# A change to a kernel

A Trainium2 kernel in Tile for eight cores. Each change is traced through the code before it is run; then its result is given, and at the end why.

## The inputs

From the reference program:

~~~python
kernel_name = 'mk_adj_preln_d2_adj_512_122af1'
def setup_float32(seed: int = 0):
    np.random.seed(seed)
    _w = jnp.asarray
    def _rec_inputs():
        import jax
        import jax.numpy as jnp
        _gk = jax.random.key(0)
        x = -0.0002928 + 1 * jax.random.normal(jax.random.fold_in(_gk, 1), (3327, 512), jnp.float32)
        _a = jax.random.bernoulli(jax.random.fold_in(_gk, 2), 0.00480914, (3327, 3327))
        _a = jnp.logical_or(_a, jnp.swapaxes(_a, -1, -2))
        _a = jnp.logical_or(_a, jnp.eye(3327, dtype=bool))
        _af = _a.astype(jnp.float32)
        _af = _af * jax.random.uniform(jax.random.fold_in(_gk, 3), (3327, 3327), jnp.float32, 0.05, 5.41998)
        adj = _af
        return x, adj
    x, adj = _rec_inputs()
    def _L0_gnn_setup():
        import jax, jax.numpy as jnp
        import numpy as np
        N = 8192
        D = 512
        key = jax.random.key(0)
        ks = jax.random.split(key, 6)
        s = 1.0 / np.sqrt(D)
        return {'x': jax.random.normal(ks[0], (N, D), jnp.float32), 'spatial_encoding': jax.random.normal(ks[1], (N, N), jnp.float32), 'edge_encoding': jax.random.normal(ks[2], (N, N), jnp.float32), 'Wq': jax.random.normal(ks[3], (D, D), jnp.float32) * s, 'bq': jnp.zeros((D,), jnp.float32), 'Wk': jax.random.normal(ks[4], (D, D), jnp.float32) * s, 'bk': jnp.zeros((D,), jnp.float32), 'Wv': jax.random.normal(ks[5], (D, D), jnp.float32) * s, 'bv': jnp.zeros((D,), jnp.float32)}
    _L0_gnn_all = _L0_gnn_setup()
    _L0_gnn_in = {k: v for k, v in _L0_gnn_all.items() if k in ('Wq', 'bq', 'Wk', 'bk', 'Wv', 'bv', )}
    del _L0_gnn_all
    def _L1_gnn_setup():
        import jax, jax.numpy as jnp
        import numpy as np
        N = 4096
        D_IN = 512
        D_OUT = 512
        key = jax.random.key(0)
        k1, k2, k3 = jax.random.split(key, 3)
        X = jax.random.normal(k1, (N, D_IN), dtype=jnp.float32)
        A = jax.random.uniform(k2, (N, N), dtype=jnp.float32)
        W = jax.random.normal(k3, (D_OUT, D_IN), dtype=jnp.float32) * (1.0 / np.sqrt(D_IN))
        return {'X': X, 'A': A, 'W': W}
    _L1_gnn_all = _L1_gnn_setup()
    _L1_gnn_in = {k: v for k, v in _L1_gnn_all.items() if k in ('W', )}
    del _L1_gnn_all
    return {
        "x": x,
        "adj": adj,
        "L0_gnn_Wq": _L0_gnn_in["Wq"],
        "L0_gnn_bq": _L0_gnn_in["bq"],
        "L0_gnn_Wk": _L0_gnn_in["Wk"],
        "L0_gnn_bk": _L0_gnn_in["bk"],
        "L0_gnn_Wv": _L0_gnn_in["Wv"],
        "L0_gnn_bv": _L0_gnn_in["bv"],
        "L1_gnn_W": _L1_gnn_in["W"],
    }
def setup_inputs():
    return {k: jnp.asarray(v).astype(jnp.bfloat16) for k, v in setup_float32(0).items()}
~~~

## The kernel

This version passes the check below.

~~~python
import concourse.bass as bass
from concourse import mybir
from concourse.masks import make_identity
BF = mybir.dt.bfloat16
F32 = mybir.dt.float32
AF = mybir.ActivationFunctionType
ALU = mybir.AluOpType
AX = mybir.AxisListType
P = 128
N = 3327
D = 512
KD = 4
NT = 26
MI = 416
EPS = 1e-5
GROUP = [list(range(8))]
ISZ = [128, 128, 128, 32]
IOF = [0, 128, 256, 384]
GA = [(0, 256), (256, 160)]
ZI = [[0, 1], [2, 3]]
def input_shard_spec():
    return {}
def jcol(n):
    if n < 24:
        return 128 * (3 * (n % 8) + n // 8)
    return 3072 if n == 24 else 3199
def kk(n):
    return 127 if n == 24 else 128
def kernel(tc, ins, outs):
    nc = tc.nc
    x, adj = ins["x"], ins["adj"]
    out = outs[0]
    scale = 1.0 / (float(D) ** 0.5)
    with (
        tc.sbuf_pool(name="big", bufs=1) as big,
        tc.sbuf_pool(name="cst", bufs=1) as cst,
        tc.sbuf_pool(name="wrk", bufs=2) as wrk,
        tc.psum_pool(name="ps", bufs=8) as ps,
        tc.manual_schedule(),
    ):
        def psum(shape, dt=F32):
            return ps.tile(shape, dt, tag="ps", name="pst")
        wq = cst.tile([P, KD, D], BF, name="wq", tag="W0")
        nc.sync.dma_start(out=wq[:], in_=ins["L0_gnn_Wq"][:, :].rearrange("(k p) d -> p k d", p=P))
        ident = cst.tile([P, P], BF, name="ident")
        make_identity(nc, ident[:])
        pid = nc.partition_id()
        xo = cst.tile([P, 4, D], BF, name="xo")
        nc.scalar.dma_start(out=xo[:, 0, :], in_=x[bass.ds(pid * 384, 128), :])
        nc.scalar.preload_act_table_set("natural_log_exp_and_others")
        wks = cst.tile([P, KD, 64], BF, name="wks", tag="WK")
        nc.sync.dma_start(out=wks[:], in_=ins["L0_gnn_Wk"][:, bass.ds(pid * 64, 64)].rearrange("(k p) d -> p k d", p=P))
        bq = cst.tile([P, KD], BF, name="bq")
        nc.sync.dma_start(out=bq[:], in_=ins["L0_gnn_bq"][:].rearrange("(k p) -> p k", p=P))
        nc.sync.dma_start(out=xo[:, 1:3, :], in_=x[bass.ds(pid * 384 + 128, 256), :].rearrange("(t p) d -> p t d", p=P))
        nc.sync.dma_start(out=xo[0:16, 3, :], in_=x[bass.ds(pid * 16 + 3072, 16), :])
        nc.sync.dma_start(out=xo[16:32, 3, :], in_=x[bass.ds(pid * 16 + 3199, 16), :])
        an = big.tile([P, 4, N], BF, name="an", tag="B")
        ccs = [(0, 768), (768, 768), (1536, 768), (2304, 1023)]
        def adjload(ci):
            c0, cw = ccs[ci]
            a = nc.sync.dma_start(
                out=an[:, 0:3, c0:c0 + cw],
                in_=adj[bass.ds(pid * 384, 384), c0:c0 + cw].rearrange("(t p) d -> p t d", p=P),
            )
            return a
        def adjload_rem():
            a = nc.sync.dma_start(out=an[0:16, 3, :], in_=adj[bass.ds(pid * 16 + 3072, 16), :])
            nc.sync.dma_start(out=an[16:32, 3, :], in_=adj[bass.ds(pid * 16 + 3199, 16), :])
            return a
        adjload(0)
        ones = cst.tile([P, 1], BF, name="ones")
        nc.vector.memset(ones[:], 1.0)
        onef = cst.tile([P, 1], F32, name="onef")
        nc.vector.memset(onef[:], 1.0)
        epst = cst.tile([P, 1], F32, name="epst")
        nc.vector.memset(epst[:], EPS)
        class LN:
            def __init__(self, src, n, dst):
                self.src, self.n, self.dst = src, n, dst
                self.st = wrk.tile([P, 6], F32, name="st", bufs=4)
                self.mv = wrk.tile([P, 2], F32, name="mv", bufs=4)
                self.rs = wrk.tile([P, 1], F32, name="rs", bufs=4)
                self.nb = wrk.tile([P, 1], F32, name="nb", bufs=4)
            def S(self):
                n = self.n
                nc.vector.bn_stats(out=self.st[:n], in_=self.src)
                nc.vector.bn_aggr(out=self.mv[:n], in_=self.st[:n])
            def R(self):
                n = self.n
                nc.scalar.activation(out=self.rs[:n], in_=self.mv[:n, 1:2], func=AF.Ln, bias=epst[:n])
                nc.scalar.activation(out=self.rs[:n], in_=self.rs[:n], func=AF.Exp, scale=-0.5)
            def N(self):
                n = self.n
                nc.vector.scalar_tensor_tensor(out=self.nb[:n], in0=self.mv[:n, 0:1], scalar=-1.0, in1=self.rs[:n], op0=ALU.mult, op1=ALU.mult)
                nc.scalar.activation(out=self.dst, in_=self.src, func=AF.Relu, scale=self.rs[:n], bias=self.nb[:n])
        ho = cst.tile([P, 4, D], BF, name="ho", tag="HO")
        hto = cst.tile([P, 3, KD, P], BF, name="hto", tag="W3")
        htor = cst.tile([P, KD, 32], BF, name="htor")
        hts = [big.tile([P, 8, D], BF, name=f"ht{s}", tag=f"A{s}") for s in range(3)]
        has = [big.tile([P, 8, D], BF, name=f"ha{s}", tag=f"H{s}") for s in range(3)]
        hr = big.tile([P, 2, D], BF, name="hr", tag="R0")
        at = big.tile([P, NT, MI], BF, name="at")
        gs = cst.tile([P, KD, D], BF, name="gs", tag="GS")
        gown = cst.tile([P, 320], BF, name="gown", tag="GO")
        nc.gpsimd.memset(gown[:], 0.0)
        gall = big.tile([P, 8, 320], BF, name="gall", tag="W1")
        crow = cst.tile([1, D], BF, name="crow")
        cb = cst.tile([P, KD], F32, name="cb")
        qts = [cst.tile([P, KD, w], BF, name=f"qt{g}", tag=f"Q{g}") for g, (_, w) in enumerate(GA)]
        sst = big.tile([P, NT, MI], F32, name="sst", tag="C")
        hrt = big.tile([P, 2, KD, P], BF, name="hrt", tag="R1")
        htcopy = []
        def hT_own(t):
            n = ISZ[t]
            pt = psum([P, KD, P], BF)
            for k in range(KD):
                nc.tensor.transpose(pt[:, k, :n], ho[:n, t, k * P:(k + 1) * P], ident[:n, :n])
            dst = hto[:, t] if t < 3 else htor[:]
            htcopy.append(nc.vector.tensor_copy(out=dst, in_=pt[:, :, :n]))
        def G():
            pg = psum([P, KD, 64])
            for m in range(KD):
                for k in range(KD):
                    nc.tensor.matmul(pg[:, m, :], lhsT=wq[:, k, m * P:(m + 1) * P], rhs=wks[:, k, :], start=(k == 0), stop=(k == KD - 1))
            pc = psum([1, 64])
            for k in range(KD):
                nc.tensor.matmul(pc[:], lhsT=bq[:, k:k + 1], rhs=wks[:, k, :], start=(k == 0), stop=(k == KD - 1))
            return pg, pc
        def gcopy(pg, pc):
            nc.vector.tensor_copy(out=gown[:, 0:256], in_=pg[:].rearrange("p a b -> p (a b)"))
            nc.vector.tensor_copy(out=gown[0:1, 256:320], in_=pc[:])
        def Gin():
            nc.vector.tensor_copy(out=gs[:].rearrange("p k (r f) -> p k r f", r=8), in_=gall[:, :, 0:256].rearrange("p r (k f) -> p k r f", k=KD))
        def Cin():
            nc.vector.tensor_copy(out=crow[:].rearrange("p (r f) -> p r f", r=8), in_=gall[0:1, :, 256:320])
        def cvec():
            pc = psum([P, KD])
            for m in range(KD):
                nc.tensor.matmul(pc[:, m:m + 1], lhsT=crow[:, m * P:(m + 1) * P], rhs=ones[0:1, :], start=True, stop=True)
            nc.vector.tensor_scalar(out=cb[:], in0=pc[:], scalar1=scale, scalar2=None, op0=ALU.mult)
        def qp(g, then=lambda: None):
            for m in range(KD):
                pq = psum([P, GA[g][1]])
                for k in range(KD):
                    w = gs[:, k, m * P:(m + 1) * P]
                    if g == 0:
                        nc.tensor.matmul(pq[:].rearrange("p (t i) -> p t i", t=2), lhsT=w, rhs=hto[:, 0:2, k, :], start=(k == 0), stop=(k == KD - 1))
                    else:
                        nc.tensor.matmul(pq[:, 0:P], lhsT=w, rhs=hto[:, 2, k, :], start=(k == 0), stop=(k == KD - 1))
                if g == 1:
                    for k in range(KD):
                        nc.tensor.matmul(pq[:, P:P + 32], lhsT=gs[:, k, m * P:(m + 1) * P], rhs=htor[:, k, :], start=(k == 0), stop=(k == KD - 1))
                if m == 0:
                    then()
                nc.scalar.activation(out=qts[g][:, m, :], in_=pq[:], func=AF.Identity, scale=scale, bias=cb[:, m:m + 1])
        def adjT(n, eng, defer=False):
            pa = psum([P, 2, 384], BF)
            for u in range(2):
                c0 = jcol(n + u)
                for i in range(3):
                    nc.tensor.transpose(pa[:, u, IOF[i]:IOF[i] + P], an[:, i, c0:c0 + P], ident[:])
            def copy():
                if eng == "a":
                    nc.scalar.copy(out=at[:, n:n + 2, 0:384], in_=pa[:])
                else:
                    nc.vector.tensor_copy(out=at[:, n:n + 2, 0:384], in_=pa[:])
            if defer:
                return copy
            copy()
        def adjT_rem():
            pa = psum([P, NT, 32], BF)
            for n in range(NT):
                c0 = jcol(n)
                nc.tensor.transpose(pa[:, n, :], an[:32, 3, c0:c0 + P], ident[:32, :32])
            nc.vector.tensor_copy(out=at[:, :, 384:416], in_=pa[:])
        def hT(n, k):
            if n < 24:
                return hts[n // 8][:, n % 8, k * P:(k + 1) * P]
            return hrt[:, n - 24, k, :]
        mxs = [cst.tile([P, 2, 256], BF, name="mx0"), cst.tile([P, 3, 160], BF, name="mx1")]
        def scores(g, n0, cnt):
            g0, w = GA[g]
            pS = psum([P, cnt, w])
            for u in range(cnt):
                for k in range(KD):
                    nc.tensor.matmul(pS[:, u, :], lhsT=hT(n0 + u, k), rhs=qts[g][:, k, :], start=(k == 0), stop=(k == KD - 1))
            dst = sst[:, n0:n0 + cnt, g0:g0 + w]
            nc.vector.scalar_tensor_tensor(out=dst, in0=at[:, n0:n0 + cnt, g0:g0 + w], scalar=2.0, in1=pS[:], op0=ALU.mult, op1=ALU.add)
            cp = nc.scalar.copy
            if n0 == 0:
                cp(out=mxs[g][:], in_=dst)
            else:
                sb = wrk.tile([P, cnt, w], BF, name="sb", tag="sb", bufs=3)
                cp(out=sb[:], in_=dst)
                flush_max(g)
                pend[g].append((cnt, sb))
        pend = [[], []]
        def flush_max(g):
            while pend[g]:
                cnt, sb = pend[g].pop()
                nc.vector.tensor_tensor(out=mxs[g][:, :cnt], in0=mxs[g][:, :cnt], in1=sb[:], op=ALU.max)
        mcs = cst.tile([P, 4], BF, name="mcs")
        mb = cst.tile([P, 1, MI], F32, name="mb", tag="MB")
        mbs = [mb[:, :, g0:g0 + w] for g0, w in GA]
        def max_f(g):
            flush_max(g)
            m = mxs[g]
            nc.vector.tensor_tensor(out=m[:, 0, :], in0=m[:, 0, :], in1=m[:, 1, :], op=ALU.max)
            if g == 1:
                nc.vector.tensor_tensor(out=m[:, 0, :], in0=m[:, 0, :], in1=m[:, 2, :], op=ALU.max)
        def max_t(g):
            w = GA[g][1]
            m = mxs[g]
            pm = psum([P, 2, P], BF)
            for q, i in enumerate(ZI[g]):
                z = ISZ[i]
                nc.tensor.transpose(pm[:z, q, :], m[:, 0, q * P:q * P + z], ident[:])
            if g == 0:
                nc.vector.reduce_max(out=mcs[:, 0:2], in_=pm[:], axis=AX.X)
            else:
                nc.vector.reduce_max(out=mcs[:, 2:3], in_=pm[:, 0, :], axis=AX.X)
                nc.vector.reduce_max(out=mcs[:32, 3:4], in_=pm[:32, 1, :], axis=AX.X)
        def max_b(g):
            pb = psum([P, GA[g][1]])
            for q, i in enumerate(ZI[g]):
                z = ISZ[i]
                nc.tensor.matmul(pb[:, q * P:q * P + z], lhsT=mcs[:z, i:i + 1].to_broadcast([z, P]), rhs=ident[:z, :z], start=True, stop=True)
            nc.scalar.copy(out=mbs[g][:, 0, :], in_=pb[:])
        pT = big.tile([P, NT, MI], BF, name="pT", tag="B")
        def expo(g, n0, cnt, eng=nc.vector):
            g0, w = GA[g]
            dd = wrk.tile([P, 2, 256], F32, name="dd", tag="dd", bufs=4)
            dv = dd[:].rearrange("p a b -> p (a b)")[:, :cnt * w].rearrange("p (a b) -> p a b", a=cnt)
            eng.tensor_tensor(out=dv, in0=sst[:, n0:n0 + cnt, g0:g0 + w], in1=mbs[g].to_broadcast([P, cnt, w]), op=ALU.subtract)
            nc.scalar.activation(out=pT[:, n0:n0 + cnt, g0:g0 + w], in_=dv, func=AF.Exp)
        SUB = [nc.vector, nc.gpsimd]
        GB = [(n, min(3, NT - n)) for n in range(0, NT, 3)]
        with tc.collective(replica_groups=GROUP, sems=8, shared_outs=[gall[:]] + [h[:] for h in hts] + [h[:] for h in has] + [hr[:]]) as cc:
            pw = psum([P, P])
            def warm(c):
                for _ in range(c):
                    nc.tensor.matmul(pw[:], lhsT=ident[:], rhs=ident[:], start=True, stop=True)
            warm(32)
            cc_inc = {}
            def send_hT(t):
                cc_inc["t", t] = cc.remote_dma_broadcast_einops(hts[t][:], hto[:, t].rearrange("p k i -> p (k i)"), remote_sem=cc.sems[t], repeat="R p f -> S p R f")
            L = [LN(xo[:ISZ[t], t, :], ISZ[t], ho[:ISZ[t], t, :]) for t in range(4)]
            L[0].S()
            L[0].R()
            L[0].N()
            gcopy(*G())
            gi = cc.remote_dma_broadcast_einops(gall[:], gown[:], remote_sem=cc.sems[7], repeat="R p f -> S p R f")
            L[1].S()
            L[1].R()
            warm(8)
            hT_own(0)
            send_hT(0)
            def after(i, *dmas):
                for d in dmas:
                    tc.add_manual_dep(d.ins, i.ins.name, mybir.DependencyInfo(mybir.DependencyClass.Sync, mybir.DependencyReason.DATA), reason="behind a send")
            after(htcopy[0], adjload(1), adjload(2), adjload(3))
            L[1].N()
            L[2].S()
            L[2].R()
            L[2].N()
            warm(16)
            hT_own(1)
            send_hT(1)
            cc.wait_inc(cc.sems[7], gi, acquire=[gall[:]])
            Gin()
            c0 = adjT(0, "v", True)
            adjT(8, "a")
            c16 = adjT(16, "v", True)
            hT_own(2)
            send_hT(2)
            Cin()
            c0()
            c16()
            after(htcopy[2], adjload_rem())
            qp(0, cvec)
            L[3].S()
            L[3].R()
            L[3].N()
            cc.wait_inc(cc.sems[0], cc_inc["t", 0], acquire=[hts[0][:]])
            scores(0, 0, 2)
            for s in range(3):
                adjT(8 * s + 2, "va"[s % 2])
            hT_own(3)
            ra = cc.remote_dma_broadcast_einops(hr[:, 0, :], ho[0:16, 3, :], remote_sem=cc.sems[6], repeat="R p f -> S (R p) f")
            rb = cc.remote_dma_broadcast_einops(hr[:, 1, :], ho[16:32, 3, :], remote_sem=cc.sems[6], repeat="R p f -> S (R p) f")
            hi = [cc.remote_dma_broadcast_einops(has[s][:], ho[:, s, :], remote_sem=cc.sems[3 + s], repeat="R p f -> S p R f") for s in range(3)]
            for s in range(1, 3):
                cc.wait_inc(cc.sems[s], cc_inc["t", s], acquire=[hts[s][:]])
            cc.wait_inc(cc.sems[6], ra + rb, acquire=[hr[:]])
            for s in range(3):
                cc.wait_inc(cc.sems[3 + s], hi[s], acquire=[has[s][:]])
        for s in range(3):
            adjT(8 * s + 4, "va"[s % 2])
        scores(0, 2, 2)
        qp(1)
        for s in range(3):
            adjT(8 * s + 6, "va"[s % 2])
        scores(0, 4, 2)
        adjT(24, "a")
        for n in range(6, 24, 2):
            if n == 20:
                for u in range(2):
                    pt = psum([P, KD, P], BF)
                    for k in range(KD):
                        nc.tensor.transpose(pt[:, k, :], hr[:, u, k * P:(k + 1) * P], ident[:])
                    nc.vector.tensor_copy(out=hrt[:, u], in_=pt[:])
            scores(0, n, 2)
        scores(0, 24, 2)
        adjT_rem()
        wown = cst.tile([P, D], BF, name="wown", tag="U1")
        nc.sync.dma_start(out=wown[0:64, :], in_=ins["L0_gnn_Wv"][bass.ds(pid * 64, 64), :])
        nc.sync.dma_start(out=wown[64:128, :], in_=ins["L1_gnn_W"][bass.ds(pid * 64, 64), :])
        wto = cst.tile([P, D], BF, name="wto", tag="U0")
        wta = cst.tile([P, 8, D], BF, name="wta", tag="GS")
        bv = cst.tile([P, D], BF, name="bv")
        nc.sync.dma_start(out=bv[:], in_=ins["L0_gnn_bv"][:].partition_broadcast(P))
        dg = cst.tile([P, 4, P], BF, name="dg")
        nc.gpsimd.memset(dg[:], 0.0)
        for t in range(3):
            nc.sync.dma_start(out=dg[:, t, :], in_=adj[bass.ds(pid * 384 + 128 * t, 128), bass.ds(pid * 384 + 128 * t, 128)])
        nc.sync.dma_start(out=dg[0:16, 3, 0:16], in_=adj[bass.ds(pid * 16 + 3072, 16), bass.ds(pid * 16 + 3072, 16)])
        nc.sync.dma_start(out=dg[16:32, 3, 16:32], in_=adj[bass.ds(pid * 16 + 3199, 16), bass.ds(pid * 16 + 3199, 16)])
        def wtrans():
            pw = psum([P, KD, P], BF)
            for k in range(KD):
                nc.tensor.transpose(pw[:, k, :], wown[:, k * P:(k + 1) * P], ident[:])
            nc.scalar.copy(out=wto[:], in_=pw[:].rearrange("p a b -> p (a b)"))
        def wT(which, k):
            return wta[:, :, k * P + which * 64:k * P + which * 64 + 64]
        for q, (n, c) in enumerate(GB):
            if q == 7:
                wtrans()
            scores(1, n, c)
            if q == 1:
                max_f(0)
            if q == 2:
                max_t(0)
            if q == 3:
                max_b(0)
            if q >= 4:
                expo(0, 2 * (q - 4), 2, SUB[q % 2])
        xb = cst.tile([P, 4, D], F32, name="xb")
        x1 = xb
        h1o = cst.tile([P, 4, D], BF, name="h1o", tag="W1")
        rz = cst.tile([P, 4], F32, name="rz")
        h1s = [big.tile([P, 8, D], BF, name=f"h1{s}", tag=f"A{s}") for s in range(3)]
        h1r = big.tile([P, 2, D], BF, name="h1r", tag="R1")
        uts = [cst.tile([P, KD, w], BF, name=f"ut{g}", tag=f"U{g}") for g, (_, w) in enumerate(GA)]
        def rowtile(main, rem, n):
            if n < 24:
                return main[n // 8][:, n % 8, :]
            return rem[:, n - 24, :]
        def prod(acc, main, rem, rhs, g, n, last):
            g0, w = GA[g]
            k_ = kk(n)
            r = rowtile(main, rem, n)
            for d in range(KD):
                nc.tensor.matmul(acc[d][:], lhsT=r[:k_, d * P:(d + 1) * P], rhs=rhs[:k_, n, g0:g0 + w], start=(n == 0), stop=last and n == NT - 1)
        def evac(acc, dst):
            for d in range(KD):
                if d % 2:
                    nc.vector.tensor_copy(out=dst[:, d, :], in_=acc[d][:])
                else:
                    nc.scalar.copy(out=dst[:, d, :], in_=acc[d][:])
        zs = cst.tile([P, MI], F32, name="zs", tag="MB")
        def zred(i):
            o, z = IOF[i], ISZ[i]
            nc.vector.reduce_sum(out=zs[:, o:o + z], in_=pT[:, 0:24, o:o + z].rearrange("p n i -> p i n"), axis=AX.X)
        def zsum(g):
            pz = psum([P, 2])
            for q, i in enumerate(ZI[g]):
                z = ISZ[i]
                nc.tensor.matmul(pz[:z, q:q + 1], lhsT=zs[:, IOF[i]:IOF[i] + z], rhs=onef[:], start=True, stop=False)
                for n in (24, 25):
                    k_ = kk(n)
                    nc.tensor.matmul(pz[:z, q:q + 1], lhsT=pT[:k_, n, IOF[i]:IOF[i] + z], rhs=ones[:k_], start=False, stop=(n == 25))
            for q, i in enumerate(ZI[g]):
                z = ISZ[i]
                nc.vector.reciprocal(out=rz[:z, i:i + 1], in_=pz[:z, q:q + 1])
        def outproj(g, i):
            z = ISZ[i]
            o = IOF[i] - GA[g][0]
            po = psum([P, D])
            for d in range(KD):
                nc.tensor.matmul(po[:z], lhsT=uts[g][:, d, o:o + z], rhs=wT(0, d), start=(d == 0), stop=(d == KD - 1))
            nc.vector.scalar_tensor_tensor(out=x1[:z, i, :], in0=po[:z], scalar=rz[:z, i:i + 1], in1=xb[:z, i, :], op0=ALU.mult, op1=ALU.add)
            l = LN(x1[:z, i, :], z, h1o[:z, i, :])
            l.S()
            l.R()
            return l
        with tc.collective(replica_groups=GROUP, sems=5, shared_outs=[wta[:]] + [h[:] for h in h1s] + [h1r[:]]) as cc:
            def send(dst, src, t):
                return cc.remote_dma_broadcast_einops(dst, src, remote_sem=cc.sems[t], repeat="R p f -> S p R f")
            def sendr(dst, src):
                a = cc.remote_dma_broadcast_einops(dst[:, 0, :], src[0:16, 3, :], remote_sem=cc.sems[3], repeat="R p f -> S (R p) f")
                b = cc.remote_dma_broadcast_einops(dst[:, 1, :], src[16:32, 3, :], remote_sem=cc.sems[3], repeat="R p f -> S (R p) f")
                return a + b
            acc = [psum([P, 256]) for _ in range(KD)]
            wi = send(wta[:], wto[:], 4)
            cc.wait_inc(cc.sems[4], wi, acquire=[wta[:]])
            jobs = [lambda n=n: expo(0, n, 2, SUB[n // 2 % 2]) for n in range(10, NT, 2)]
            for q, (n, c) in enumerate(GB):
                jobs.append(lambda n=n, c=c, q=q: expo(1, n, c, SUB[q % 3 == 2]))
            for n in range(NT):
                if n == 1:
                    max_f(1)
                if n == 5:
                    max_t(1)
                if n == 8:
                    max_b(1)
                if jobs and (n % 2 == 0 or n > 12):
                    jobs.pop(0)()
                prod(acc, has, hr, pT, 0, n, True)
            for j in jobs:
                j()
            zred(0)
            evac(acc, uts[0])
            zred(1)
            zred(2)
            zred(3)
            for i in range(4):
                z = ISZ[i]
                nc.gpsimd.tensor_tensor(out=xb[:z, i, :], in0=xo[:z, i, :], in1=bv[:z], op=ALU.add)
            acc = [psum([P, 160]) for _ in range(KD)]
            for n in range(NT):
                if n == 6:
                    zsum(0)
                if n == 8:
                    l0 = outproj(0, 0)
                    l1 = outproj(0, 1)
                    l0.N()
                    e0 = send(h1s[0][:], h1o[:, 0, :], 0)
                    l1.N()
                    e1 = send(h1s[1][:], h1o[:, 1, :], 1)
                prod(acc, has, hr, pT, 1, n, True)
            evac(acc, uts[1])
            zsum(1)
            l2 = outproj(1, 2)
            l3 = outproj(1, 3)
            l2.N()
            e2 = send(h1s[2][:], h1o[:, 2, :], 2)
            l3.N()
            e3 = sendr(h1r, h1o)
            for s, e in enumerate((e0, e1, e2)):
                cc.wait_inc(cc.sems[s], e, acquire=[h1s[s][:]])
            cc.wait_inc(cc.sems[3], e3, acquire=[h1r[:]])
        dj = cst.tile([P, 4], F32, name="dj")
        dm = wrk.tile([P, 4, P], F32, name="dm", tag="dd", bufs=4)
        nc.vector.tensor_tensor(out=dm[:], in0=dg[:], in1=ident[:].unsqueeze(1).to_broadcast([P, 4, P]), op=ALU.mult)
        nc.vector.reduce_sum(out=dj[:], in_=dm[:], axis=AX.X)
        dsc = cst.tile([P, 4], F32, name="dsc")
        nc.scalar.activation(out=dsc[:], in_=dj[:], func=AF.Ln, bias=1.0)
        nc.scalar.activation(out=dsc[:], in_=dsc[:], func=AF.Exp, scale=-0.5)
        zts = [cst.tile([P, KD, w], BF, name=f"zt{g}", tag=f"Q{g}") for g, (_, w) in enumerate(GA)]
        tpo = cst.tile([P, 4, D], BF, name="tpo", tag="W0")
        tpa = big.tile([P, 3, 8, D], BF, name="tpa", tag="C")
        tps = [tpa[:, s] for s in range(3)]
        tpr = big.tile([P, 2, D], BF, name="tpr", tag="R0")
        def own(acc, g):
            for q, i in enumerate(ZI[g]):
                for d in range(KD):
                    z = ISZ[i]
                    o = IOF[i] - GA[g][0]
                    nc.tensor.matmul(acc[d][:, o:o + z], lhsT=h1o[:z, i, d * P:(d + 1) * P], rhs=ident[:z, :z], start=False, stop=(q == 1))
        def temp(g, i):
            z = ISZ[i]
            o = IOF[i] - GA[g][0]
            po = psum([P, D])
            for d in range(KD):
                nc.tensor.matmul(po[:z], lhsT=zts[g][:, d, o:o + z], rhs=wT(1, d), start=(d == 0), stop=(d == KD - 1))
            nc.scalar.activation(out=tpo[:z, i, :], in_=po[:z], func=AF.Copy, scale=dsc[:z, i:i + 1])
        oo = cst.tile([P, 4, D], BF, name="oo", tag="HO")
        identf = cst.tile([P, P], F32, name="identf", tag="GO")
        make_identity(nc, identf[:])
        def finish(i, src, c0=0, cw=D):
            z = ISZ[i]
            rl = wrk.tile([P, D], F32, name="rl", tag="dd", bufs=4)
            nc.scalar.activation(out=rl[:z, :cw], in_=src, func=AF.Relu, scale=dsc[:z, i:i + 1])
            nc.vector.tensor_tensor(out=oo[:z, i, c0:c0 + cw], in0=rl[:z, :cw], in1=x1[:z, i, c0:c0 + cw], op=ALU.add)
        def second(acc, i, n, c0=0, cw=D):
            k_ = kk(n)
            nc.tensor.matmul(acc[:], lhsT=at[:k_, n, IOF[i]:IOF[i] + P], rhs=rowtile(tps, tpr, n)[:k_, c0:c0 + cw], start=(n == 0), stop=False)
        def second_own(acc, i, c0=0, cw=D):
            nc.tensor.matmul(acc[:], lhsT=ident[:], rhs=tpo[:, i, c0:c0 + cw], start=False, stop=True)
        with tc.collective(replica_groups=GROUP, sems=4, shared_outs=[tpa[:], tpr[:]]) as cc:
            acc = [psum([P, 256]) for _ in range(KD)]
            for n in range(NT):
                prod(acc, h1s, h1r, at, 0, n, False)
            own(acc, 0)
            evac(acc, zts[0])
            acc = [psum([P, 160]) for _ in range(KD)]
            for n in range(NT):
                if n == 4:
                    temp(0, 0)
                    e0 = send(tps[0], tpo[:, 0, :], 0)
                    temp(0, 1)
                    e1 = send(tps[1], tpo[:, 1, :], 1)
                prod(acc, h1s, h1r, at, 1, n, False)
            own(acc, 1)
            evac(acc, zts[1])
            cc.wait_inc(cc.sems[0], e0, acquire=[tps[0]])
            a0 = psum([P, D])
            for n in range(8):
                second(a0, 0, n)
            temp(1, 2)
            e2 = send(tps[2], tpo[:, 2, :], 2)
            temp(1, 3)
            e3 = sendr(tpr, tpo)
            cc.wait_inc(cc.sems[1], e1, acquire=[tps[1]])
            cc.wait_inc(cc.sems[2], e2, acquire=[tps[2]])
            cc.wait_inc(cc.sems[3], e3, acquire=[tpr[:]])
        oa = [big.tile([P, 8, D], BF, name=f"oa{s}", tag=f"H{s}") for s in range(2)]
        ob = [big.tile([P, 8, 256], BF, name=f"ob{s}", tag=f"A{s}") for s in range(2)]
        orr = big.tile([P, 2, D], BF, name="orr", tag="R1")
        ov = out[0:3072, :].rearrange("(r t p) d -> t p r d", t=3, p=P)
        with tc.collective(replica_groups=GROUP, sems=5, shared_outs=[o[:] for o in oa] + [o[:] for o in ob] + [orr[:]]) as cc:
            a1 = psum([P, D])
            for n in range(8, 16):
                second(a0, 0, n)
            for n in range(16):
                second(a1, 1, n)
            for n in range(16, NT):
                second(a0, 0, n)
            second_own(a0, 0)
            finish(0, a0[:])
            f0 = send(oa[0][:], oo[:, 0, :], 0)
            for n in range(16, NT):
                second(a1, 1, n)
            second_own(a1, 1)
            finish(1, a1[:])
            f1 = send(oa[1][:], oo[:, 1, :], 1)
            pr = psum([P, KD, 32])
            for d in range(KD):
                for n in range(NT):
                    k_ = kk(n)
                    nc.tensor.matmul(pr[:, d, :], lhsT=rowtile(tps, tpr, n)[:k_, d * P:(d + 1) * P], rhs=at[:k_, n, 384:416], start=(n == 0), stop=False)
                nc.tensor.matmul(pr[:, d, :], lhsT=tpo[:32, 3, d * P:(d + 1) * P], rhs=ident[:32, :32], start=False, stop=True)
            rT = cst.tile([P, KD, 32], F32, name="rT", tag="WK")
            nc.vector.tensor_copy(out=rT[:], in_=pr[:])
            c0 = psum([P, 256])
            for n in range(NT):
                second(c0, 2, n, 0, 256)
                if n == 8:
                    pq = psum([P, D])
                    for d in range(KD):
                        nc.tensor.transpose(pq[:32, d * P:(d + 1) * P], rT[:, d, :], identf[:])
                    finish(3, pq[:32])
                    f3 = sendr(orr, oo)
            second_own(c0, 2, 0, 256)
            finish(2, c0[:], 0, 256)
            f2 = send(ob[0][:], oo[:, 2, 0:256], 2)
            c1 = psum([P, 256])
            for n in range(NT):
                second(c1, 2, n, 256, 256)
            second_own(c1, 2, 256, 256)
            finish(2, c1[:], 256, 256)
            f4 = send(ob[1][:], oo[:, 2, 256:512], 4)
            cc.wait_inc(cc.sems[0], f0, acquire=[oa[0][:]])
            cc.wait_inc(cc.sems[1], f1, acquire=[oa[1][:]])
            cc.wait_inc(cc.sems[3], f3, acquire=[orr[:]])
            cc.wait_inc(cc.sems[2], f2, acquire=[ob[0][:]])
            cc.wait_inc(cc.sems[4], f4, acquire=[ob[1][:]])
            nc.sync.dma_start(out=ov[0], in_=oa[0][:])
            nc.sync.dma_start(out=ov[1], in_=oa[1][:])
            nc.sync.dma_start(out=out[3072:3200, :], in_=orr[:, 0, :])
            nc.sync.dma_start(out=out[3200:3327, :], in_=orr[1:128, 1, :])
            nc.sync.dma_start(out=ov[2][:, :, 0:256], in_=ob[0][:])
            nc.sync.dma_start(out=ov[2][:, :, 256:512], in_=ob[1][:])
~~~

## The check

Each version is built for the chip and then run in the instruction-level simulator with its race detector on. The run must end, and the outputs must be finite and agree with the reference within bounds. A version can fail by a data race, a semaphore race, a deadlock, NaN or inf, wrong values, a read of memory that it has not written, or a refusal by the build. The simulator fills memory that was never written with NaN and refuses most reads of bytes that still belong to an earlier tile. Tile gives a tile its slot at its first write; tiles of one tag take their slots in the order in which the code first writes them, while other ready work may be reordered; a deadlock over slots is found when the kernel is built.

## Change 1, to the kernel above

~~~diff
--- before.py
+++ after.py
@@ -178,7 +178,7 @@
             if n < 24:
                 return hts[n // 8][:, n % 8, k * P:(k + 1) * P]
             return hrt[:, n - 24, k, :]
-        mxs = [cst.tile([P, 2, 256], BF, name="mx0"), cst.tile([P, 3, 160], BF, name="mx1")]
+        mxs = [cst.tile([P, 2, 256], BF, name="mx0", tag="MX0"), cst.tile([P, 3, 160], BF, name="mx1", tag="MX1")]
         def scores(g, n0, cnt):
             g0, w = GA[g]
             pS = psum([P, cnt, w])
@@ -339,12 +339,12 @@
             scores(1, n, c)
             if q == 1:
                 max_f(0)
-            if q == 2:
+            if q == 3:
                 max_t(0)
-            if q == 3:
+            if q == 4:
                 max_b(0)
-            if q >= 4:
-                expo(0, 2 * (q - 4), 2, SUB[q % 2])
+            if q >= 5:
+                expo(0, 2 * (q - 5), 2, SUB[(q + 1) % 2])
         xb = cst.tile([P, 4, D], F32, name="xb")
         x1 = xb
         h1o = cst.tile([P, 4, D], BF, name="h1o", tag="W1")
@@ -368,15 +368,15 @@
                     nc.vector.tensor_copy(out=dst[:, d, :], in_=acc[d][:])
                 else:
                     nc.scalar.copy(out=dst[:, d, :], in_=acc[d][:])
-        zs = cst.tile([P, MI], F32, name="zs", tag="MB")
+        zss = [cst.tile([P, w], F32, name=f"zs{g}", tag=f"MX{g}") for g, (_, w) in enumerate(GA)]
         def zred(i):
             o, z = IOF[i], ISZ[i]
-            nc.vector.reduce_sum(out=zs[:, o:o + z], in_=pT[:, 0:24, o:o + z].rearrange("p n i -> p i n"), axis=AX.X)
+            nc.vector.reduce_sum(out=zss[i // 2][:, o % 256:o % 256 + z], in_=pT[:, 0:24, o:o + z].rearrange("p n i -> p i n"), axis=AX.X)
         def zsum(g):
             pz = psum([P, 2])
             for q, i in enumerate(ZI[g]):
                 z = ISZ[i]
-                nc.tensor.matmul(pz[:z, q:q + 1], lhsT=zs[:, IOF[i]:IOF[i] + z], rhs=onef[:], start=True, stop=False)
+                nc.tensor.matmul(pz[:z, q:q + 1], lhsT=zss[g][:, q * P:q * P + z], rhs=onef[:], start=True, stop=False)
                 for n in (24, 25):
                     k_ = kk(n)
                     nc.tensor.matmul(pz[:z, q:q + 1], lhsT=pT[:k_, n, IOF[i]:IOF[i] + z], rhs=ones[:k_], start=False, stop=(n == 25))
@@ -404,24 +404,26 @@
             acc = [psum([P, 256]) for _ in range(KD)]
             wi = send(wta[:], wto[:], 4)
             cc.wait_inc(cc.sems[4], wi, acquire=[wta[:]])
-            jobs = [lambda n=n: expo(0, n, 2, SUB[n // 2 % 2]) for n in range(10, NT, 2)]
+            jobs = [lambda n=n: expo(0, n, 2, SUB[n // 2 % 2]) for n in range(8, NT, 2)]
             for q, (n, c) in enumerate(GB):
                 jobs.append(lambda n=n, c=c, q=q: expo(1, n, c, SUB[q % 3 == 2]))
+                if q in (1, 3):
+                    jobs.append(lambda q=q: zred(q // 2))
             for n in range(NT):
                 if n == 1:
                     max_f(1)
-                if n == 5:
+                if n == 7:
                     max_t(1)
-                if n == 8:
+                if n == 10:
                     max_b(1)
                 if jobs and (n % 2 == 0 or n > 12):
                     jobs.pop(0)()
                 prod(acc, has, hr, pT, 0, n, True)
+            while len(jobs) > 5:
+                jobs.pop(0)()
+            evac(acc, uts[0])
             for j in jobs:
                 j()
-            zred(0)
-            evac(acc, uts[0])
-            zred(1)
             zred(2)
             zred(3)
             for i in range(4):
~~~

### Trace

1. The diff, hunk by hunk.
 - `mxs`: the two running-max tiles get tags `MX0` and `MX1` in `cst` (bufs=1).
 - GB loop: `max_t(0)` moves from q=2 to q=3, `max_b(0)` from q=3 to q=4, and `expo(0, ...)` now starts at q=5 with index `2 * (q - 5)` and engine `SUB[(q + 1) % 2]`.
 - `zs` [P,416] F32 on tag `MB` becomes `zss`, F32 tiles of 256 and 160 columns on `MX0` and `MX1`. `zred` and `zsum` are reindexed.
 - Job list: `expo(0)` jobs start at 8, and `zred(0)` and `zred(1)` become jobs. `max_t(1)` and `max_b(1)` move to n=7 and n=10. A `while len(jobs) > 5` loop and `evac` now precede the remaining jobs.
 - No semaphore, send or `wait_inc` is touched.

2. Tag sizes. mx0 is 2·256·2 = 1024 bytes and zs0 is 256·4 = 1024 bytes. mx1 is 3·160·2 = 960 bytes and zs1 is 160·4 = 640 bytes. Neither slot grows, and `MB` now holds only `mb`, 1664 bytes as before. Space is unchanged.

3. Could zs0 take the `MX0` slot while mx0 is still live? The accessors of mx0 are the `cp(out=mxs[g][:], in_=dst)` of `scores(0, 0, 2)`, the flushes, `max_f(0)` at q=1, and the transposes `m[:, 0, q * P:q * P + z]` of `max_t(0)` at q=3. The first write of zs0 is `zred(0)`, in the next collective, after all of those in program order. Tile makes the first write wait for the release, which depends on those readers. The PE transposes of `max_t(0)` need nothing that `zred(0)` makes, so the wait is met.
 For mx1 the last reader is `max_t(1)` at n=7 of the product loop, and the first write of zs1 is `zred(2)`, after that loop. Order within each tag is mx then zs. Closed.

4. Moved q steps. q runs 0..8 (GB has nine groups, the last (24, 2)).
 - q=1: `max_f(0)` flushes the last pending block of group 0 and folds the two slices.
 - q=3: `max_t(0)` fills mcs columns 0 and 1.
 - q=4: `max_b(0)` writes `mbs[0]`.
 - q=5: `expo(0, 0)` reads `mbs[0]`; q=6 gives n=2, q=7 n=4, q=8 n=6.
 Pairs 0..7 are thus done, each after the max. Engines are vector, gpsimd, vector, gpsimd. The gpsimd operands are sst, mb and dd, all in SBUF, so the PSUM ban does not apply.
 Does the delayed first write of `pT` on tag `B` meet `an`? The last read of `an` is in `adjT_rem()`, before the GB loop. Closed.

5. Job count and order. The `expo(0)` jobs are 8,10,...,24: nine. The appended jobs are E1(0), E1(1), zred(0), E1(2), E1(3), zred(1), E1(4)..E1(8): eleven. Total 20. With q=1, `q // 2` is 0; with q=3 it is 1; the lambda binds q by default argument.
 Pops come at n=0,2,4,6,8,10,12 (seven) and at n=13..25 (thirteen), also 20.
 - n=0: expo(0, 8). n=2: 10. n=4: 12. n=6: 14. n=8: 16. n=10: 18. n=12: 20. n=13: 22. n=14: 24.
 - n=15: E1(0). n=16: E1(1). n=17: zred(0). n=18, 19: E1(2), E1(3). n=20: zred(1). n=21..25: E1(4)..E1(8).
 The list is empty after the loop, so both the `while` and the final `for j in jobs` do nothing.

6. Does a `prod` read a pT row before its exponential is traced? `prod(..., 0, n, True)` reads `rhs[:k_, n, 0:256]`. Rows 0..7 come from the GB loop. Rows 8, 9 are written by the pop at n=0, rows 16, 17 at n=8, rows 20, 21 at n=12, rows 24, 25 at n=14. Each comes well before its use, so every read has an earlier writer and Tile gives it a true dependency.

7. Does E1(0) come after its max? `max_f(1)` is at n=1, `max_t(1)` at n=7, `max_b(1)` at n=10, and E1(0) at n=15. At n=10 `max_b(1)` is traced before that trip's pop, which is group 0 work anyway. `mbs[1]` is columns 256:416 of mb, disjoint from the columns still read by group 0. Closed.

8. Do the zred jobs read complete rows? `zred(0)` reads `pT[:, 0:24, 0:128]`. The last of those rows, 22 and 23, were traced at n=13; `zred(1)` is the same over 128:256. `zred(2)` and `zred(3)` run after the loop, when E1(7) (rows 21..23) is done. Row 24, where only 127 partitions count, stays out of the reduction and is added in `zsum` with `kk(24)` = 127.

9. Indices of the split sum. `zred` writes `zss[i // 2]` at `o % 256`: i=0 gives tile 0, 0:128; i=1 tile 0, 128:256; i=2 tile 1, 0:128; i=3 o=384, tile 1, 128:160. The widths 256 and 160 are exactly filled. `zsum(g)` reads q=0 as 0:z and q=1 as 128:128+z, with ZI giving z = 128,128 and 128,32. Writer and reader agree, and every read column is written. The operands stay F32 in SBUF with `onef` as the F32 right side; the reduction output is still F32.

10. Slot or queue cycle? On the vector engine, `zred(0)` waits for ScalarE exponentials up to row 23. Those need dd tiles from subtractions traced earlier, and their `mbs[0]`. The ScalarE copy of `max_b(1)` waits for PE, which waits for the `max_t(1)` reductions, earlier in the vector queue. All edges run backwards in program order.
 PSUM: four `acc` tiles stay open through the loop while pm and pb take one more each. That is at most six of eight, apart from earlier score tiles whose readers were already traced. `evac` frees the four and needs the products; zred(0) and zred(1) before it depend on nothing after it. `zsum(0)`, at n=6 of the next loop, has zs0 written earlier.

11. PSUM banks: `pm`, `pb` and `acc` are separate live tiles and hence separate banks. No new flag pattern appears: `zsum` keeps `start=True` on the first matmul of each column, and each group closes before the next column opens.

12. Weighing. The riskiest new access is zs0's write into the mx0 slot; it is closed by `max_t(0)` at q=3, the last mx0 reader, against `zred(0)` at n=17 of the following loop. The early `zred(0)` is closed by expo(0, 24) being popped at n=14. Values are the same sums and exponentials as before. No fault was found, and a pass is forecast.

Verdict before the run: it passes the check (chance of passing: 92 in 100).

### Result

The version passed the check.

## Why change 1 passed

A near version deadlocked:

~~~text
concourse.bass_interp.DeadlockException: Deadlock detected!
Tile zs_915 (needed by I-1037, InstTensorReduce from kernel.py::374) is waiting for a slot of tag 'MB' of pool 'cst' (bufs=1); all of that tag's slots are held by mb_164.
If the tiles on a line above must be live at the same time, raise bufs= for their tag or give some of them another tag.
Core 0, ins I-1050, InstTensorTensor from kernel.py::235 deadlocked waiting for instruction I-1037, InstTensorReduce from kernel.py::374 to start in instruction I-1050
Core 0, ins I-1051, InstActivation from kernel.py::236 deadlocked waiting for instruction I-1050, InstTensorTensor from kernel.py::235 to complete in instruction I-1051
[cut]
~~~

From that version to this one:

~~~diff
--- before.py
+++ after.py
@@ -179,5 +179,5 @@
                 return hts[n // 8][:, n % 8, k * P:(k + 1) * P]
             return hrt[:, n - 24, k, :]
-        mxs = [cst.tile([P, 2, 256], BF, name="mx0"), cst.tile([P, 3, 160], BF, name="mx1")]
+        mxs = [cst.tile([P, 2, 256], BF, name="mx0", tag="MX0"), cst.tile([P, 3, 160], BF, name="mx1", tag="MX1")]
         def scores(g, n0, cnt):
             g0, w = GA[g]
@@ -369,13 +369,13 @@
                 else:
                     nc.scalar.copy(out=dst[:, d, :], in_=acc[d][:])
-        zs = cst.tile([P, MI], F32, name="zs", tag="MB")
+        zss = [cst.tile([P, w], F32, name=f"zs{g}", tag=f"MX{g}") for g, (_, w) in enumerate(GA)]
         def zred(i):
             o, z = IOF[i], ISZ[i]
-            nc.vector.reduce_sum(out=zs[:, o:o + z], in_=pT[:, 0:24, o:o + z].rearrange("p n i -> p i n"), axis=AX.X)
+            nc.vector.reduce_sum(out=zss[i // 2][:, o % 256:o % 256 + z], in_=pT[:, 0:24, o:o + z].rearrange("p n i -> p i n"), axis=AX.X)
         def zsum(g):
             pz = psum([P, 2])
             for q, i in enumerate(ZI[g]):
                 z = ISZ[i]
-                nc.tensor.matmul(pz[:z, q:q + 1], lhsT=zs[:, IOF[i]:IOF[i] + z], rhs=onef[:], start=True, stop=False)
+                nc.tensor.matmul(pz[:z, q:q + 1], lhsT=zss[g][:, q * P:q * P + z], rhs=onef[:], start=True, stop=False)
                 for n in (24, 25):
                     k_ = kk(n)
~~~

The place most likely to break is the slot of the row-sum tile, because `zred(0)` and `zred(1)` are now popped among the group 1 exponentials. With one slot per tag, a tile's first write waits for the release of the previous tile, which waits for all its accessors.

The near version kept `zs` on tag `MB`, behind `mb`. Its message says that `zs_915`, needed by the reduction I-1037, waits for a slot held by `mb_164`, and that I-1050, an InstTensorTensor, waits for I-1037 to start. Line 235, counted from the hunk headers, is the `eng.tensor_tensor` of `expo`, and every `expo(0, ...)` is popped before `zred(0)`, so I-1050 is the subtraction of a later `expo(1, ...)`, which reads `mbs[1]`, a view of `mb`. So the reduction needs `mb` released, the release needs every later subtraction, and those that `SUB` gives to the vector engine stand behind the reduction on its in-order queue. That is a cycle.

Here `zss` sits on `MX0` and `MX1`. The last readers of `mx0` are the transposes of `max_t(0)` at q=3 of the GB loop, ahead of `zred(0)` at n=17. The last readers of `mx1` are in `max_t(1)` at n=7, ahead of `zred(2)` after the loop. No release waits on work behind the reduction. The deciding rule, release after all accessors, is Tile's; the message shows the slot still held by `mb_164`.

On a chip. No chip run of this version is shown, and a pass in the simulator leaves that open.

The trace in hindsight. The forecast was right. Steps 3 and 10 decided it: step 3 names the last readers of `mx0` and `mx1` before the new tiles' first writes, and step 10 finds that `zred(0)` waits only on earlier work. Recounted: 9 + 11 = 20 jobs, 7 + 13 = 20 pops, `zred(0)` at n=17, `zred(1)` at n=20, `expo(0, 24)` at n=14, 1024 and 1024 bytes, 960 and 640 bytes. Two details are wrong, without effect on the forecast: step 4 says "Pairs 0..7" where it means rows 0..7, four pairs, and step 12 closes the early `zred(0)` with `expo(0, 24)` at n=14, although the reduction stops at row 23, whose `expo(0, 22)` is popped at n=13, as step 8 says. The trace did not say why leaving `MB` mattered; step 2 only notes that `MB` "now holds only `mb`". The result settles the slot doubt of step 3 and the queue doubt of step 10.

To carry over. Under `tc.manual_schedule()`, when a reduction is moved in among jobs that still read a one-slot tag's current tile, check that the reduction's output does not take that tag's slot, since later readers on the same in-order queue then stand behind the write that waits for them.
